# A change to a kernel

A Trainium2 kernel in Tile for eight cores. Each change is traced through the code before it is run; then its result is given, and at the end why.

## The inputs

From the reference program:

~~~python
kernel_name = 'mk_flamingo_gated_d1_seqx_r2_c3399b'
~~~

The reference program's inputs, by name, type and shape, before any split over the cores:

~~~text
x: bfloat16 [4, 1024, 1024]
ctx_2048: bfloat16 [4, 1024, 1024]
g_xattn: bfloat16 [1]
g_ffn: bfloat16 [1]
L0_xattn_Wq: bfloat16 [1024, 1024]
L0_xattn_bq: bfloat16 [1024]
L0_xattn_Wk: bfloat16 [1024, 1024]
L0_xattn_bk: bfloat16 [1024]
L0_xattn_Wv: bfloat16 [1024, 1024]
L0_xattn_bv: bfloat16 [1024]
L0_xattn_Wo: bfloat16 [1024, 1024]
L0_xattn_bo: bfloat16 [1024]
L0_ffn_w_gate: bfloat16 [1024, 64]
L0_ffn_w_shared_up: bfloat16 [1024, 512]
L0_ffn_w_shared_down: bfloat16 [256, 1024]
L0_ffn_w_up: bfloat16 [64, 1024, 256]
L0_ffn_w_down: bfloat16 [64, 128, 1024]
~~~

## The kernel

This version passes the check below. Parts that the changes do not touch are left out, as marked.

~~~python
from contextlib import ExitStack
import numpy as np
import ml_dtypes
import concourse.tile as tile
from concourse import mybir, bass
from concourse.libnrt import PhysicalAddress, get_dma_mask_from_physical, logical_to_physical_core_id
from concourse.kernels.custom_comms.operand import DstId, remote_transfer
GROUPS = [list(range(8))]
F16 = mybir.dt.float16
BF = mybir.dt.bfloat16
F32 = mybir.dt.float32
I32 = mybir.dt.int32
U32 = mybir.dt.uint32
ACT = mybir.ActivationFunctionType
ALU = mybir.AluOpType
AX = mybir.AxisListType
CAP = 512.0
NX = 2
def input_shard_spec():
    s = (None, ("core_b", "hbm"), None)
    w = (("core_a", "core_b", "hbm"), None)
    e = (("core_b", "hbm"), None, None)
    return {"x": s, "ctx_2048": s, "L0_xattn_Wq": w, "L0_xattn_Wk": w, "L0_xattn_Wv": w, "L0_xattn_Wo": w,
            "L0_ffn_w_up": e, "L0_ffn_w_down": e}
def sends(tc, cc, sem, items):
    for arm in tc.SwitchCoreId([mybir.EngineType.Pool], n=128):
        r = arm.logical % 8
        base = arm.logical - r
        ps = arm.pa.phys
        for dst_rank, src, dst in items(r):
            pd = logical_to_physical_core_id(base + dst_rank, arm.node_id_4, trn_type="TRN2")
            pa = PhysicalAddress.from_phys(pd)
            m = get_dma_mask_from_physical(ps, pd)
            cc.remote_dma_fused([remote_transfer(dst_ids=[DstId(rid=pa.rid, pnc=pa.pnc)], dma_engine_mask=m,
                                                 remote_sem=sem.sem, src=src, dst=dst)])
def kernel(tc, ins, outs):
# ... lines 37 to 39 left out
    V, S, G, P = nc.vector, nc.scalar, nc.gpsimd, nc.tensor
    out = outs[0]
    pid = nc.partition_id()
    SQ = nc.sync
# ... lines 44 to 57 left out
    t_io = nc.inline_tensor(np.broadcast_to(np.repeat(np.arange(16), 128)[None], (128, 2048)).astype(f16), name="t_io")
    t_c16 = nc.inline_tensor(c16, name="t_c16")
    t_idbf = nc.inline_tensor(eye.astype(ml_dtypes.bfloat16), name="t_idbf")
    cf = (1025 + np.arange(128, dtype=np.float32))[:, None].copy()
    t_cf = nc.inline_tensor(cf, name="t_cf")
# ... lines 63 to 74 left out
    t_fl = nc.inline_tensor(fl, name="t_fl")
    vd = nc.dram_tensor("vd", [512, 1024], F16)
    rec = [nc.dram_tensor(f"rec{h}", [8, 256, 1024], BF) for h in range(2)]
    xD = [nc.dram_tensor(f"xD{h}", [1024, 1024], F16) for h in range(2)]
    partD = [nc.dram_tensor(f"partD{h}", [3, 128, 2048], F16) for h in range(2)]
    acc = [nc.dram_tensor(f"acc{h}", [1024 + 128, 1024], F16) for h in range(2)]
    st = ExitStack()
    with st:
        cst = st.enter_context(tc.sbuf_pool(name="cst", bufs=1))
        ps = st.enter_context(tc.psum_pool(name="ps", bufs=1))
        big = cst.tile([128, 4 * 8192], BF, name="big")
        mine = [cst.tile([128, 8, 32], F32, name=f"mine{h}") for h in range(2)]
        RTs = [cst.tile([128, 8, 2, 16], F32, name=f"RTs{h}") for h in range(2)]
        idbf = cst.tile([128, 128], BF, name="idbf")
        SQ.dma_start(out=idbf[:], in_=t_idbf[:])
        k16 = cst.tile([128, 1560], F16, name="k16")
# ... lines 91 to 94 left out
        kf = cst.tile([128, 1], F32, name="kf")
        def mm():
            return ps.tile([128, 512], F32, name="pm", tag="mm", bufs=2)
        ev = [0]
        def evac(o, i):
            ev[0] += 1
            if ev[0] % 2:
                V.tensor_copy(o, i)
            else:
                S.copy(o, i)
        x2 = [cst.tile([128, 2, 1024], F32, name=f"x2{h}") for h in range(2)]
        xn2T = [cst.tile([128, 8, 256], F16, name=f"xn2T{h}") for h in range(2)]
        with tc.collective(replica_groups=GROUPS, shared_outs=[big[:]] + [m[:] for m in mine] + [t[:] for t in partD] +
                           [t[:] for t in xD] + [t[:] for t in rec], sems=16) as cc:
            sm_w, sm_rt, sm_x, sm_p, sm_o = cc.sems[0:4], cc.sems[4:6], cc.sems[6:8], cc.sems[8:10], cc.sems[10:12]
            pa = ExitStack()
            qkv = pa.enter_context(tc.sbuf_pool(name="qkv", bufs=1, reuse_waits="tile"))
            pj = pa.enter_context(tc.sbuf_pool(name="pj", bufs=1, reuse_waits="tile"))
            V2 = qkv.tile([128, 64, 128], F16, name="V2")
            Qa = qkv.tile([128, 64, 128], F16, name="Qa")
            Ka = qkv.tile([128, 64, 128], F16, name="Ka")
            scr = V2[:].rearrange("p r m -> p (r m)").bitcast(BF)
            wns = [scr[:, i * 1024:(i + 1) * 1024] for i in range(4)]
            wown = [scr[:, (4 + i) * 1024:(5 + i) * 1024] for i in range(4)]
            bvb = pj.tile([128, 1024], BF, name="bvb")
            bob = pj.tile([128, 1024], BF, name="bob")
            xn2 = [pj.tile([128, 2, 1024], F16, name=f"xn2{h}") for h in range(2)]
            qn = pid // 4
            ct = [pj.tile([128, 2, 1024], BF, name="ct", tag="ct", bufs=1) for h in range(1)]
            xt = [pj.tile([128, 2, 1024], BF, name="xt", tag="xt", bufs=1) for h in range(1)]
            def load_in(t, name, h):
                SQ.dma_start(out=t[:], in_=ins[name][bass.ds(qn + 2 * h, 1)].rearrange("n (p b) c -> p (n b) c", b=2))
            names = ("L0_xattn_Wk", "L0_xattn_Wv", "L0_xattn_Wq", "L0_xattn_Wo")
            SQ.dma_start(out=wns[0], in_=ins[names[0]][:])
            load_in(ct[0], "ctx_2048", 0)
            SQ.dma_start(out=wns[1], in_=ins[names[1]][:])
            load_in(xt[0], "x", 0)
            SQ.dma_start(out=k16[:], in_=t_c16[:])
            for i in (2, 3):
                SQ.dma_start(out=wns[i], in_=ins[names[i]][:])
            for i in range(4):
                tt = ps.tile([128, 8, 128], BF, name="tt", tag="tr", bufs=2)
# ... lines 137 to 142 left out
            wv = [big[:, i * 8192:(i + 1) * 8192].rearrange("p (o c m) -> p o c m", o=8, c=8) for i in range(4)]
            bqk = cst.tile([16, 128], BF, name="bqk")
            SQ.dma_start(out=bqk[0:8], in_=ins["L0_xattn_bq"][:].rearrange("(o p) -> o p", p=128))
            SQ.dma_start(out=bqk[8:16], in_=ins["L0_xattn_bk"][:].rearrange("(o p) -> o p", p=128))
            gtmp = cst.tile([128, 2], BF, name="gtmp")
# ... lines 148 to 154 left out
            tg = cst.tile([128, 2], F32, name="tg")
# ... lines 156 to 160 left out
            bp = ps.tile([128, 16], BF, name="bp", tag="tr", bufs=2)
            P.transpose(bp[:], bqk[:], idbf[0:16, 0:16])
            bqkf = cst.tile([128, 2, 8], F32, name="bqkf")
            V.tensor_copy(bqkf[:].rearrange("p a o -> p (a o)"), bp[:])
            def layernorm(xin, xout, pool):
                stt = pool.tile([128, 2, 6], F32, name="stt", tag="stt", bufs=2)
                mv = pool.tile([128, 2], F32, name="mv", tag="mv", bufs=2)
                for h in range(2):
                    V.bn_stats(stt[:, h], xin[:, h * 512:h * 512 + 512])
                V.bn_aggr(mv[:], stt[:])
                rs = pool.tile([128, 1], F32, name="rs", tag="rs", bufs=2)
                V.tensor_scalar(rs[:], mv[:, 1:2], 1e-5, None, op0=ALU.add)
                S.activation(rs[:], rs[:], ACT.Ln)
                S.activation(rs[:], rs[:], ACT.Exp, scale=-0.5)
                V.tensor_scalar(xout, xin, mv[:, 0:1], rs[:], op0=ALU.subtract, op1=ALU.mult)
            cT, xT = [None, None], [None, None]
            def prep(h):
                if h:
                    ct.append(pj.tile([128, 2, 1024], BF, name="ct", tag="ct", bufs=1))
                    xt.append(pj.tile([128, 2, 1024], BF, name="xt", tag="xt", bufs=1))
                    load_in(ct[1], "ctx_2048", 1)
                    load_in(xt[1], "x", 1)
                cT[h] = pj.tile([128, 8, 256], BF, name="cT", tag="cT", bufs=2)
                for b in range(2):
                    t2 = ps.tile([128, 8, 128], BF, name="t2", tag="tr", bufs=2)
                    for c in range(8):
                        P.transpose(t2[:, c], ct[h][:, b, c * 128:c * 128 + 128], idbf[:])
                    evac(cT[h][:, :, b * 128:b * 128 + 128], t2[:])
                xT[h] = pj.tile([128, 8, 256], F16, name="xTh", tag="xaT", bufs=3)
                for b in range(2):
                    xn = pj.tile([128, 1024], F16, name="xn", tag="nat", bufs=4)
                    layernorm(xt[h][:, b], xn[:], pj)
                    t1 = ps.tile([128, 8, 128], F16, name="t1", tag="tr", bufs=2)
                    for c in range(8):
                        P.transpose(t1[:, c], xn[:, c * 128:c * 128 + 128], id16)
                    evac(xT[h][:, :, b * 128:b * 128 + 128], t1[:])
                for b in range(2):
                    V.scalar_tensor_tensor(x2[h][:, b], bob[:], tg[:, 0:1], xt[h][:, b], op0=ALU.mult, op1=ALU.add)
            def proj_qk(dst, W, src, bi, lo, n):
                for oc in range(8):
                    pm = mm()
                    for c in range(8):
                        P.matmul(pm[:, 0:n], W[:, oc, c], src[:, c], start=c == 0, stop=c == 7)
                    for od in range(2):
                        o = dst[0:64].rearrange("p r (t h) -> p (r t) h", h=16)[:, lo:lo + n, 2 * oc + od]
                        i = pm[od * 64:od * 64 + 64, 0:n]
                        bb = bqkf[od * 64:od * 64 + 64, bi, oc:oc + 1]
                        if od:
                            S.activation(o, i, ACT.Identity, bias=bb)
                        else:
                            V.tensor_scalar(o, i, bb, None, op0=ALU.add)
            def proj(h):
                proj_qk(Ka, wv[0], cT[h][:], 1, h * 256, 256)
                for b2 in range(2):
                    b = 2 * h + b2
                    vs = pj.tile([128, 1024], F16, name="vs", tag="nat", bufs=4)
                    for hf in range(2):
                        pm = mm()
                        for c in range(8):
                            P.matmul(pm[:], cT[h][:, c, b2 * 128:b2 * 128 + 128], wv[1][:, hf * 4:hf * 4 + 4, c, :], start=c == 0, stop=c == 7)
                        V.tensor_tensor(vs[:, hf * 512:hf * 512 + 512], pm[:], bvb[:, hf * 512:hf * 512 + 512], op=ALU.add)
                    SQ.dma_start(out=vd[b * 128:b * 128 + 128, :], in_=vs[:])
                    SQ.dma_start(out=V2[:, b * 16:b * 16 + 16, 0:64],
                                 in_=vd[b * 128:b * 128 + 128, :].rearrange("n (g d) -> (n g) d", d=64).rearrange("(r p) d -> p r d", p=128))
                proj_qk(Qa, wv[2], xT[h][:], 0, h * 256, 256)
                zt = pj.tile([128, 1024], F16, name="zt", tag="zt", bufs=1)
                V.tensor_scalar(zt[:], vs[:], 1e9, None, op0=ALU.is_gt)
                for i in range(9):
                    SQ.dma_start(out=acc[h][i * 128:i * 128 + 128, :], in_=zt[:])
            aTs = []
            def attn(h):
                for b in range(2):
                    g0 = h * 32 + b * 16
                    nmax = pj.tile([128, 16], F32, name="nmax", tag="nmax", bufs=2)
                    for q in range(4):
                        pm = ps.tile([128, 4, 128], F32, name="psc", tag="sc", bufs=2)
                        for j in range(4):
                            g = g0 + q * 4 + j
                            P.matmul(pm[:, j], Qa[0:72, g], Ka[0:72, g], start=True, stop=True)
                        V.tensor_reduce(nmax[:, q * 4:q * 4 + 4], pm[:], axis=AX.X, op=ALU.max, negate=True)
                    nm16 = pj.tile([128, 16], F16, name="nm16", tag="nm16", bufs=2)
                    V.tensor_scalar(nm16[:], nmax[:], 1.0 / 64, None, op0=ALU.mult)
                    tm = ps.tile([16, 128], F16, name="tm", tag="tr", bufs=2)
                    P.transpose(tm[:], nm16[:], id16)
                    nmT = pj.tile([16, 128], F16, name="nmT", tag="nmT", bufs=2)
                    V.tensor_copy(nmT[:], tm[:])
                    SQ.dma_start(out=Qa[72:73, g0:g0 + 16, :], in_=nmT[:])
                aT = pj.tile([128, 8, 256], F16, name="aT", tag="xaT", bufs=3)
                aTs.append(aT)
                for q in range(8):
                    pm = ps.tile([128, 4, 128], F32, name="psc", tag="sc", bufs=2)
                    for j in range(4):
                        g = h * 32 + q * 4 + j
                        P.matmul(pm[:, j], Ka[0:73, g], Qa[0:73, g], start=True, stop=True)
                    pt = pj.tile([128, 4, 128], F16, name="pt", tag="pt", bufs=3)
                    S.activation(pt[:], pm[:], ACT.Exp)
                    pv = ps.tile([128, 4, 128], F32, name="pv", tag="pv", bufs=2)
                    for j in range(4):
                        g = h * 32 + q * 4 + j
                        P.matmul(pv[:, j], V2[:, g], pt[:, j], start=True, stop=True)
                    rl = pj.tile([64, 512], F32, name="rl", tag="rl", bufs=2)
                    S.activation(rl[:], pv[64:128].rearrange("p j m -> p (j m)"), ACT.Ln)
                    S.activation(rl[:], rl[:], ACT.Exp, scale=-1.0)
                    for od in range(2):
                        a = pv[0:64].rearrange("p j (t h) -> p (j t) h", h=16)[:, :, od::2].rearrange("p n h -> p h n")
                        r_ = rl[:].rearrange("p (n h) -> p n h", h=16)[:, :, od::2].rearrange("p n h -> p h n")
                        V.tensor_tensor(aT[od * 64:od * 64 + 64, :, q * 32:q * 32 + 32], a, r_, op=ALU.mult)
            def wo_ln2(h):
                aT = aTs[h]
                for b in range(2):
                    for hf in range(2):
                        pm = mm()
                        for c in range(8):
                            P.matmul(pm[:], aT[:, c, b * 128:b * 128 + 128], wv[3][:, hf * 4:hf * 4 + 4, c, :], start=c == 0, stop=c == 7)
                        sl = x2[h][:, b, hf * 512:hf * 512 + 512]
                        V.scalar_tensor_tensor(sl, pm[:], tg[:, 0:1], sl, op0=ALU.mult, op1=ALU.add)
                    layernorm(x2[h][:, b], xn2[h][:, b], cst)
                    t1 = ps.tile([128, 8, 128], F16, name="t1", tag="tr", bufs=2)
                    for c in range(8):
                        P.transpose(t1[:, c], xn2[h][:, b, c * 128:c * 128 + 128], id16)
                    evac(xn2T[h][:, :, b * 128:b * 128 + 128], t1[:])
            def gate(h):
                for b in range(2):
                    pg = ps.tile([128, 64], F32, name="pg", tag="sc", bufs=2)
                    for c in range(8):
                        P.matmul(pg[:], xn2T[h][:, c, b * 128:b * 128 + 128], wg[:, c], start=c == 0, stop=c == 7)
                    s = cst.tile([128, 64], F32, name="s", tag="s", bufs=2)
                    S.activation(s[:], pg[:], ACT.Exp, scale=-1.0)
                    V.tensor_scalar(s[:], s[:], 1.0, None, op0=ALU.add)
                    V.reciprocal(s[:], s[:])
                    m8 = cst.tile([128, 8], F32, name="m8", tag="m8", bufs=2)
                    V.max(m8[:], s[:])
                    sm = cst.tile([128, 1], F32, name="sm", tag="sm", bufs=2)
                    V.tensor_reduce(sm[:], m8[:, 0:6], axis=AX.X, op=ALU.add)
                    V.reciprocal(sm[:], sm[:])
                    V.memset(m8[:, 6:8], -1.0)
                    rp = cst.tile([128, 64], F32, name="rp", tag="rp", bufs=2)
                    V.match_replace(rp[:], m8[:], s[:], -2.0)
                    V.tensor_scalar(rp[:], rp[:], 0.0, None, op0=ALU.is_lt)
                    V.tensor_scalar(s[:], s[:], sm[:], 1e-30, op0=ALU.mult, op1=ALU.max)
                    for s2 in range(2):
                        V.tensor_tensor(RTs[h][:, s2 * 4:s2 * 4 + 4, b, :], s[:].rearrange("p (q e) -> p q e", q=4),
                                        rp[:].rearrange("p (q e) -> p q e", q=4), op=ALU.mult)
            qr = pid % 4
            base = [cst.tile([128, 16], F32, name=f"base{h}") for h in range(2)]
            def exchange(h):
                cc.remote_dma_broadcast_einops(mine[h][:], RTs[h][:].rearrange("p s b e -> p s (b e)"), remote_sem=sm_rt[h],
                                               rearrange="R p S f -> S p R f")
                cc.wait_inc(sm_rt[h], 16, acquire=[mine[h][:]])
                SQ.dma_start(out=xD[h][bass.ds(qr * 256, 256), :].rearrange("(p b) c -> p (b c)", b=2), in_=xn2[h][:].rearrange("p b c -> p (b c)"))
                def items(r):
                    dst = xD[h][(r % 4) * 256:(r % 4) * 256 + 256, :].rearrange("(p b) c -> p (b c)", b=2)
                    return [(r ^ k, xn2[h][:].rearrange("p b c -> p (b c)"), dst) for k in (1, 2, 3)]
                sends(tc, cc, sm_x[h], items)
                cc.wait_inc(sm_x[h], 48, acquire=[xD[h][:]], expected_ns=6000)
            def shared(h):
                hT = cst.tile([128, 2, 256], F16, name="hT", tag="hT", bufs=2)
                for k in range(2):
                    pm = mm()
                    for y in range(2):
                        for c in range(8):
                            P.matmul(pm[:, y * 256:y * 256 + 256], wsu[:, c, (y * 2 + k) * 128:(y * 2 + k) * 128 + 128], xn2T[h][:, c, :], start=c == 0, stop=c == 7)
                    sg = cst.tile([128, 256], F16, name="sgs", tag="sgs", bufs=2)
                    S.activation(sg[:], pm[:, 256:512], ACT.Silu)
                    V.tensor_tensor(hT[:, k], pm[:, 0:256], sg[:], op=ALU.mult)
                for b in range(2):
                    for hf in range(2):
                        pm = mm()
                        for k in range(2):
                            P.matmul(pm[:], hT[:, k, b * 128:b * 128 + 128], wsd[:, k, hf * 512:hf * 512 + 512], start=k == 0, stop=k == 1)
                        sl = x2[h][:, b, hf * 512:hf * 512 + 512]
                        V.scalar_tensor_tensor(sl, pm[:], tg[:, 1:2], sl, op0=ALU.mult, op1=ALU.add)
            SQ.dma_start(out=kf[:], in_=t_cf[:])
            flg = cst.tile([128, 2], F32, name="flg")
            wg = cst.tile([128, 8, 64], BF, name="wg")
            base_init = V.memset(base[0][:], 0.0)
            prep(0)
            proj(0)
            prep(1)
            attn(0)
            SQ.dma_start(out=flg[:], in_=t_fl[bass.ds(pid, 1), :].to_broadcast([128, 2]))
            SQ.dma_start(out=wg[:], in_=ins["L0_ffn_w_gate"][:].rearrange("(c p) e -> p c e", p=128))
            wo_ln2(0)
            gate(0)
            exchange(0)
            proj(1)
            attn(1)
            wo_ln2(1)
            gate(1)
            exchange(1)
            pa.close()
            mo = st.enter_context(tc.sbuf_pool(name="mo", bufs=1, reuse_waits="tile"))
            wsu = mo.tile([128, 8, 512], BF, name="wsu")
            wsd_t = mo.tile([128, 2, 1024], BF, name="wsd")
            wsd = wsd_t[:]
            SQ.dma_start(out=wsu[:], in_=ins["L0_ffn_w_shared_up"][:].rearrange("(c p) e -> p c e", p=128))
            SQ.dma_start(out=wsd, in_=ins["L0_ffn_w_shared_down"][:].rearrange("(c p) e -> p c e", p=128))
            shared(0)
            WU, WD = [], []
            for e in range(16):
                if e < 8:
                    wt = big[:, 8192 + e * 3072:8192 + (e + 1) * 3072]
                else:
                    wt = mo.tile([128, 3072], BF, name=f"wl{e}")[:]
                WU.append(wt[:, 0:2048].rearrange("p (c m) -> p c m", c=8))
                WD.append(wt[:, 2048:3072])
                SQ.dma_start(out=WU[e], in_=ins["L0_ffn_w_up"][e].rearrange("(c p) m -> p c m", p=128))
                SQ.dma_start(out=WD[e], in_=ins["L0_ffn_w_down"][e])
            scrA = big[:, 0:8192].bitcast(F16)
            AV = scrA[:, 0:4096].rearrange("p (v a m) -> p v a m", v=2, a=16)
            Bh = scrA[:, 4096:6144]
            Bw = Bh.rearrange("p (m b e) -> p b m e", b=16, e=8)
            iorep = scrA[:, 6144:8192].rearrange("p (a m) -> p a m", a=16)
            SQ.dma_start(out=scrA[:, 6144:8192], in_=t_io[:])
            def route(h):
                T = {}
                m3 = mine[h][:]
                mq = mo.tile([128, 4, 2, 16], F32, name="mq", tag="mq", bufs=1)
                mqf = mq[:].rearrange("p r b e -> p r (b e)")
                V.tensor_scalar(mqf, m3[:, 0:4], flg[:, 1:2], None, op0=ALU.mult)
                V.scalar_tensor_tensor(mqf, m3[:, 4:8], flg[:, 0:1], mqf, op0=ALU.mult, op1=ALU.add)
                mk = mo.tile([128, 4, 2, 16], F16, name="mk", tag="mk", bufs=1)
                V.tensor_scalar(mk[:], mq[:], 0.0, None, op0=ALU.is_gt)
                ma = mo.tile([128, 8, 2, 16], F16, name="ma", tag="ma", bufs=1)
                V.tensor_scalar(ma[:].rearrange("p r b e -> p r (b e)"), m3, 0.0, None, op0=ALU.is_gt)
                pc = ps.tile([128, 16, 16], F32, name="pc", tag="sc", bufs=2)
                P.matmul(pc[:].rearrange("p k e -> p (k e)"), ones, ma[:].rearrange("p r b e -> p (r b e)"), start=True, stop=True)
                cl = mo.tile([128, 2, 16], F32, name="cl", tag="cl", bufs=1)
                for q in range(2):
                    V.tensor_reduce(cl[:, q], pc[:, q * 8:q * 8 + 8].rearrange("p k e -> p e k"), axis=AX.X, op=ALU.add)
                if h == 0:
                    V.tensor_tensor(base[1][:], cl[:, 0], cl[:, 1], op=ALU.add)
                bs = mo.tile([128, 16], F32, name="bs", tag="bs", bufs=1)
                V.scalar_tensor_tensor(bs[:], cl[:, 0], flg[:, 0:1], base[h][:], op0=ALU.mult, op1=ALU.add)
                nq = mo.tile([128, 16], F32, name="nq", tag="nq", bufs=1)
                V.tensor_scalar(nq[:], cl[:, 0], flg[:, 1:2], None, op0=ALU.mult)
                V.scalar_tensor_tensor(nq[:], cl[:, 1], flg[:, 0:1], nq[:], op0=ALU.mult, op1=ALU.add)
                ms = mo.tile([128, 4, 16], F16, name="ms", tag="ms", bufs=1)
                V.tensor_tensor(ms[:], mk[:, :, 0], mk[:, :, 1], op=ALU.add)
                pp = ps.tile([128, 4, 16], F32, name="pp", tag="sc", bufs=2)
                P.matmul(pp[:], tri, ms[:], start=True, stop=False)
                for j in range(1, 4):
                    P.matmul(pp[:, j:4], ones, ms[:, 0:4 - j], start=False, stop=j == 3)
                pos = mo.tile([128, 4, 2, 16], F32, name="pos", tag="pos", bufs=1)
                V.tensor_copy(pos[:, :, 0], pp[:])
                V.tensor_tensor(pos[:, :, 1], pp[:], mk[:, :, 0], op=ALU.add)
                ok = mo.tile([128, 8, 16], F32, name="ok", tag="ok", bufs=1)
                w16 = mo.tile([128, 8, 16], F16, name="w16", tag="w16", bufs=1)
                posv = pos[:].rearrange("p r b e -> p (r b) e")
                V.tensor_tensor(ok[:], posv, bs[:].unsqueeze(1).to_broadcast([128, 8, 16]), op=ALU.add)
                V.scalar_tensor_tensor(w16[:].rearrange("p k e -> p (k e)"), ok[:].rearrange("p k e -> p (k e)"), CAP,
                                       mq[:].rearrange("p r b e -> p (r b e)"), op0=ALU.is_lt, op1=ALU.mult)
                p1 = mo.tile([128, 128], F32, name="p1", tag="p1", bufs=1)
                V.scalar_tensor_tensor(p1[:], pos[:].rearrange("p r b e -> p (r b e)"), 1.0, mk[:].rearrange("p r b e -> p (r b e)"),
                                       op0=ALU.add, op1=ALU.mult)
                pi = mo.tile([128, 128], I32, name="pi", tag="pi", bufs=1)
                V.tensor_scalar(pi[:], p1[:], -1.0, None, op0=ALU.add)
                ai = mo.tile([128, 128], I32, name="ai", tag="ai", bufs=1)
                bi = mo.tile([128, 128], I32, name="bi", tag="bi", bufs=1)
                V.tensor_scalar(ai[:], pi[:], 4, None, op0=ALU.arith_shift_right)
                V.tensor_scalar(bi[:], pi[:], 15, None, op0=ALU.bitwise_and)
                af = mo.tile([128, 128], F16, name="af", tag="af", bufs=1)
                bf_ = mo.tile([128, 128], F16, name="bf_", tag="bf_", bufs=1)
# ... lines 424 to 432 left out
                LL = ps.tile([128, 2, 2, 2, 8], F32, name="LL", tag="sc", bufs=2)
                for eg in range(2):
                    L = ps.tile([128, 2, 16, 8], F32, name="L", tag="pv", bufs=2)
# ... lines 436 to 438 left out
                    Lm = mo.tile([128, 2, 16, 8], F16, name="Lm", tag="Lm", bufs=2)
# ... lines 440 to 443 left out
                NT = 16 + NX
                f = mo.tile([128, 2, NT], F32, name="f", tag="f", bufs=2)
                for eg in range(2):
                    V.tensor_copy(f[:, :, eg * 8:eg * 8 + 8], LL[:, eg, :, 0, :])
                fo = mo.tile([128, 2, 16], F32, name="fo", tag="fo", bufs=1)
                for eg in range(2):
                    V.tensor_copy(fo[:, :, eg * 8:eg * 8 + 8], LL[:, eg, :, 1, :])
                xe = mo.tile([128, 16], F32, name="xe", tag="xe", bufs=1)
                V.tensor_scalar(xe[:], nq[:], 128.0, None, op0=ALU.is_gt)
                cs = mo.tile([128, 2, 16], F32, name="cs", tag="cs", bufs=1)
# ... lines 454 to 459 left out
                exn = mo.tile([128, NX], F32, name="exn", tag="exn", bufs=1)
                for xi in range(NX):
                    mx = mo.tile([128, 16], F32, name="mx", tag="mx", bufs=2)
                    V.scalar_tensor_tensor(mx[:], cs[:, cur], float(xi + 1), xe[:], op0=ALU.is_equal, op1=ALU.mult)
                    t_ = mo.tile([128, 3, 16], F32, name="t_", tag="t_", bufs=2)
                    V.tensor_tensor(t_[:, 0:2], fo[:], mx[:].unsqueeze(1).to_broadcast([128, 2, 16]), op=ALU.mult)
                    V.tensor_tensor(t_[:, 2], mx[:], iota, op=ALU.mult)
                    r3 = mo.tile([128, 3], F32, name="r3", tag="r3", bufs=2)
# ... lines 468 to 470 left out
                exi = mo.tile([128, NX], I32, name="exi", tag="exi", bufs=2)
                V.tensor_copy(exi[:], exn[:])
                gi = mo.tile([128, NT], U32, name="gi", tag="gi", bufs=2)
                V.tensor_scalar(gi[:], f[:, 0], -1.0, 0.0, op0=ALU.add, op1=ALU.max)
                si = mo.tile([128, NT], U32, name="si", tag="si", bufs=2)
                z_ = mo.tile([128, NT], F32, name="z_", tag="z_", bufs=1)
# ... lines 477 to 479 left out
            def moe(h, R):
                gi, si, f, exi = R
                tiles = list(range(16)) + [16 + i for i in range(NX)]
                for n, t in enumerate(tiles):
                    if t < 16:
                        wu, wd = WU[t], WD[t]
                    else:
                        xi = t - 16
                        ev_ = SQ.value_load(exi[0:1, xi:xi + 1], min_val=0, max_val=15)
                        wx = wsu[:].rearrange("p c e -> p (c e)")
                        wu = wx[:, 0:2048].rearrange("p (c m) -> p c m", c=8)
                        wd = wx[:, 2048:3072]
                        SQ.dma_start(out=wu, in_=ins["L0_ffn_w_up"][bass.ds(ev_, 1)].rearrange("n (c p) m -> p (n c) m", p=128))
                        SQ.dma_start(out=wd, in_=ins["L0_ffn_w_down"][bass.ds(ev_, 1)].rearrange("n p m -> p (n m)"))
                    xg = mo.tile([128, 1024], F16, name="xg", tag=f"xg{h}", bufs=2)
                    G.indirect_dma_start(out=xg[:], out_offset=None, in_=xD[h][:], in_offset=bass.IndirectOffsetOnAxis(ap=gi[:, t:t + 1], axis=0))
                    tp = ps.tile([128, 8, 128], F16, name="tp", tag="tr", bufs=2)
                    for c in range(8):
                        P.transpose(tp[:, c], xg[:, c * 128:c * 128 + 128], id16)
                    xgT = mo.tile([128, 8, 128], F16, name="xgT", tag="xgT", bufs=3)
                    V.tensor_copy(xgT[:], tp[:])
                    pu = mm()
                    for y in range(2):
                        for c in range(8):
                            P.matmul(pu[:, y * 128:y * 128 + 128], wu[:, c, y * 128:y * 128 + 128], xgT[:, c], start=c == 0, stop=c == 7)
                    sg = mo.tile([128, 128], F16, name="sg", tag="sg", bufs=2)
                    hh = mo.tile([128, 128], F16, name="hh", tag="hh", bufs=2)
                    S.activation(sg[:], pu[:, 0:128], ACT.Silu)
                    V.tensor_tensor(hh[:], pu[:, 128:256], sg[:], op=ALU.mult)
                    y = mo.tile([128, 1024], F16, name="y", tag=f"y{h}", bufs=2)
                    for hf in range(2):
                        pd = ps.tile([128, 512], F32, name="pd", tag="pv", bufs=2)
                        P.matmul(pd[:], hh[:], wd[:, hf * 512:hf * 512 + 512], start=True, stop=True)
                        S.activation(y[:, hf * 512:hf * 512 + 512], pd[:], ACT.Copy, scale=f[:, 1, t:t + 1])
                    G.indirect_dma_start(out=acc[h][:], out_offset=bass.IndirectOffsetOnAxis(ap=si[:, t:t + 1], axis=0),
                                         in_=y[:], in_offset=None, compute_op=ALU.add)
            def ret(h):
                def items(r):
                    o = []
                    for k in (1, 2, 3):
                        d = (r ^ k) % 4
                        o.append((r ^ k, acc[h][d * 256:d * 256 + 256, :].rearrange("(p b) c -> p (b c)", b=2), partD[h][k - 1]))
                    return o
                sends(tc, cc, sm_p[h], items)
                own = mo.tile([128, 2048], F16, name="own", tag="own", bufs=1)
                SQ.dma_start(out=own[:], in_=acc[h][bass.ds(qr * 256, 256), :].rearrange("(p b) c -> p (b c)", b=2))
                cc.wait_inc(sm_p[h], 16 * 3, acquire=[partD[h][:]], expected_ns=6000)
                for i in range(3):
                    t = mo.tile([128, 2048], F16, name="prt", tag="prt", bufs=2)
                    SQ.dma_start(out=t[:], in_=partD[h][i])
                    V.tensor_tensor(own[:], own[:], t[:], op=ALU.add)
                ob = mo.tile([128, 2048], F16, name="ob", tag="prt", bufs=2)[:].bitcast(BF)
                V.scalar_tensor_tensor(ob, own[:], tg[:, 1:2], x2[h][:].rearrange("p b c -> p (b c)"), op0=ALU.mult, op1=ALU.add)
                sends(tc, cc, sm_o[h], lambda r: [(0, ob, rec[h][r].rearrange("(p b) c -> p (b c)", b=2))])
            def final(h):
                with tc.If(pid == 0):
                    cc.wait_inc(sm_o[h], 16 * 4 + 8 * 4, acquire=[rec[h][:]], expected_ns=6000)
                    of = out[:].rearrange("n t c -> (n t) c")
                    for r in range(8):
                        SQ.dma_start(out=of[h * 2048 + r * 256:h * 2048 + r * 256 + 256], in_=rec[h][r])
            R0 = route(0)
            shared(1)
# ... lines 542 to 549 left out
~~~

## The check

Each version is built for the chip and then run in the instruction-level simulator with its race detector on. The run must end, and the outputs must be finite and agree with the reference within bounds. A version can fail by a data race, a semaphore race, a deadlock, NaN or inf, wrong values, a read of memory that it has not written, or a refusal by the build. The simulator fills memory that was never written with NaN and refuses most reads of bytes that still belong to an earlier tile. Tile gives a tile its slot at its first write; tiles of one tag take their slots in the order in which the code first writes them, while other ready work may be reordered; a deadlock over slots is found when the kernel is built.

## Change 1, to the kernel above

~~~diff
--- before.py
+++ after.py
@@ -102,6 +102,7 @@
                 V.tensor_copy(o, i)
             else:
                 S.copy(o, i)
+        rt = st.enter_context(tc.sbuf_pool(name="rt", bufs=1))
         x2 = [cst.tile([128, 2, 1024], F32, name=f"x2{h}") for h in range(2)]
         xn2T = [cst.tile([128, 8, 256], F16, name=f"xn2T{h}") for h in range(2)]
         with tc.collective(replica_groups=GROUPS, shared_outs=[big[:]] + [m[:] for m in mine] + [t[:] for t in partD] +
@@ -114,24 +115,21 @@
             Qa = qkv.tile([128, 64, 128], F16, name="Qa")
             Ka = qkv.tile([128, 64, 128], F16, name="Ka")
             scr = V2[:].rearrange("p r m -> p (r m)").bitcast(BF)
-            wns = [scr[:, i * 1024:(i + 1) * 1024] for i in range(4)]
+            wns = [scr[:, (i % 2) * 1024:(i % 2 + 1) * 1024] for i in range(4)]
             wown = [scr[:, (4 + i) * 1024:(5 + i) * 1024] for i in range(4)]
+            ct = [pj.tile([128, 2, 1024], BF, name="ct", tag="ct", bufs=1) for h in range(1)]
+            xt = [pj.tile([128, 2, 1024], BF, name="xt", tag="xt", bufs=1) for h in range(1)]
+            cT = [pj.tile([128, 8, 256], BF, name="cT", tag="cT", bufs=2) for h in range(2)]
             bvb = pj.tile([128, 1024], BF, name="bvb")
             bob = pj.tile([128, 1024], BF, name="bob")
             xn2 = [pj.tile([128, 2, 1024], F16, name=f"xn2{h}") for h in range(2)]
             qn = pid // 4
-            ct = [pj.tile([128, 2, 1024], BF, name="ct", tag="ct", bufs=1) for h in range(1)]
-            xt = [pj.tile([128, 2, 1024], BF, name="xt", tag="xt", bufs=1) for h in range(1)]
             def load_in(t, name, h):
                 SQ.dma_start(out=t[:], in_=ins[name][bass.ds(qn + 2 * h, 1)].rearrange("n (p b) c -> p (n b) c", b=2))
             names = ("L0_xattn_Wk", "L0_xattn_Wv", "L0_xattn_Wq", "L0_xattn_Wo")
             SQ.dma_start(out=wns[0], in_=ins[names[0]][:])
             load_in(ct[0], "ctx_2048", 0)
             SQ.dma_start(out=wns[1], in_=ins[names[1]][:])
-            load_in(xt[0], "x", 0)
-            SQ.dma_start(out=k16[:], in_=t_c16[:])
-            for i in (2, 3):
-                SQ.dma_start(out=wns[i], in_=ins[names[i]][:])
             for i in range(4):
                 tt = ps.tile([128, 8, 128], BF, name="tt", tag="tr", bufs=2)
                 for c in range(8):
@@ -140,6 +138,12 @@
                 dst = big[:, i * 8192:(i + 1) * 8192].rearrange("p (r f) -> p r f", r=8)
                 cc.remote_dma_broadcast_einops(dst, wown[i], remote_sem=sm_w[i], repeat="R p f -> S p R f")
                 cc.wait_inc(sm_w[i], 16, acquire=[dst])
+                if i == 0:
+                    SQ.dma_start(out=wns[2], in_=ins[names[2]][:])
+                    load_in(xt[0], "x", 0)
+                    SQ.dma_start(out=k16[:], in_=t_c16[:])
+                if i == 1:
+                    SQ.dma_start(out=wns[3], in_=ins[names[3]][:])
             wv = [big[:, i * 8192:(i + 1) * 8192].rearrange("p (o c m) -> p o c m", o=8, c=8) for i in range(4)]
             bqk = cst.tile([16, 128], BF, name="bqk")
             SQ.dma_start(out=bqk[0:8], in_=ins["L0_xattn_bq"][:].rearrange("(o p) -> o p", p=128))
@@ -173,22 +177,21 @@
                 S.activation(rs[:], rs[:], ACT.Ln)
                 S.activation(rs[:], rs[:], ACT.Exp, scale=-0.5)
                 V.tensor_scalar(xout, xin, mv[:, 0:1], rs[:], op0=ALU.subtract, op1=ALU.mult)
-            cT, xT = [None, None], [None, None]
+            xT = [None, None]
             def prep(h):
                 if h:
                     ct.append(pj.tile([128, 2, 1024], BF, name="ct", tag="ct", bufs=1))
                     xt.append(pj.tile([128, 2, 1024], BF, name="xt", tag="xt", bufs=1))
                     load_in(ct[1], "ctx_2048", 1)
                     load_in(xt[1], "x", 1)
-                cT[h] = pj.tile([128, 8, 256], BF, name="cT", tag="cT", bufs=2)
                 for b in range(2):
                     t2 = ps.tile([128, 8, 128], BF, name="t2", tag="tr", bufs=2)
                     for c in range(8):
                         P.transpose(t2[:, c], ct[h][:, b, c * 128:c * 128 + 128], idbf[:])
                     evac(cT[h][:, :, b * 128:b * 128 + 128], t2[:])
-                xT[h] = pj.tile([128, 8, 256], F16, name="xTh", tag="xaT", bufs=3)
-                for b in range(2):
-                    xn = pj.tile([128, 1024], F16, name="xn", tag="nat", bufs=4)
+                xT[h] = pj.tile([128, 8, 256], F16, name="xTh", tag="xaT", bufs=2)
+                for b in range(2):
+                    xn = pj.tile([128, 1024], F16, name="xn", tag="nat", bufs=3)
                     layernorm(xt[h][:, b], xn[:], pj)
                     t1 = ps.tile([128, 8, 128], F16, name="t1", tag="tr", bufs=2)
                     for c in range(8):
@@ -213,7 +216,7 @@
                 proj_qk(Ka, wv[0], cT[h][:], 1, h * 256, 256)
                 for b2 in range(2):
                     b = 2 * h + b2
-                    vs = pj.tile([128, 1024], F16, name="vs", tag="nat", bufs=4)
+                    vs = pj.tile([128, 1024], F16, name="vs", tag="nat", bufs=3)
                     for hf in range(2):
                         pm = mm()
                         for c in range(8):
@@ -223,10 +226,10 @@
                     SQ.dma_start(out=V2[:, b * 16:b * 16 + 16, 0:64],
                                  in_=vd[b * 128:b * 128 + 128, :].rearrange("n (g d) -> (n g) d", d=64).rearrange("(r p) d -> p r d", p=128))
                 proj_qk(Qa, wv[2], xT[h][:], 0, h * 256, 256)
-                zt = pj.tile([128, 1024], F16, name="zt", tag="zt", bufs=1)
-                V.tensor_scalar(zt[:], vs[:], 1e9, None, op0=ALU.is_gt)
+                zt = pj.tile([128, 512], F16, name="zt", tag="zt", bufs=1)
+                V.tensor_scalar(zt[:], vs[:, 0:512], 1e9, None, op0=ALU.is_gt)
                 for i in range(9):
-                    SQ.dma_start(out=acc[h][i * 128:i * 128 + 128, :], in_=zt[:])
+                    SQ.dma_start(out=acc[h][i * 128:i * 128 + 128, :].rearrange("p (a c) -> p a c", a=2), in_=zt[:].unsqueeze(1).to_broadcast([128, 2, 512]))
             aTs = []
             def attn(h):
                 for b in range(2):
@@ -245,14 +248,14 @@
                     nmT = pj.tile([16, 128], F16, name="nmT", tag="nmT", bufs=2)
                     V.tensor_copy(nmT[:], tm[:])
                     SQ.dma_start(out=Qa[72:73, g0:g0 + 16, :], in_=nmT[:])
-                aT = pj.tile([128, 8, 256], F16, name="aT", tag="xaT", bufs=3)
+                aT = pj.tile([128, 8, 256], F16, name="aT", tag="xaT", bufs=2)
                 aTs.append(aT)
                 for q in range(8):
                     pm = ps.tile([128, 4, 128], F32, name="psc", tag="sc", bufs=2)
                     for j in range(4):
                         g = h * 32 + q * 4 + j
                         P.matmul(pm[:, j], Ka[0:73, g], Qa[0:73, g], start=True, stop=True)
-                    pt = pj.tile([128, 4, 128], F16, name="pt", tag="pt", bufs=3)
+                    pt = pj.tile([128, 4, 128], F16, name="pt", tag="pt", bufs=2)
                     S.activation(pt[:], pm[:], ACT.Exp)
                     pv = ps.tile([128, 4, 128], F32, name="pv", tag="pv", bufs=2)
                     for j in range(4):
@@ -330,97 +333,55 @@
                             P.matmul(pm[:], hT[:, k, b * 128:b * 128 + 128], wsd[:, k, hf * 512:hf * 512 + 512], start=k == 0, stop=k == 1)
                         sl = x2[h][:, b, hf * 512:hf * 512 + 512]
                         V.scalar_tensor_tensor(sl, pm[:], tg[:, 1:2], sl, op0=ALU.mult, op1=ALU.add)
-            SQ.dma_start(out=kf[:], in_=t_cf[:])
-            flg = cst.tile([128, 2], F32, name="flg")
-            wg = cst.tile([128, 8, 64], BF, name="wg")
-            base_init = V.memset(base[0][:], 0.0)
-            prep(0)
-            proj(0)
-            prep(1)
-            attn(0)
-            SQ.dma_start(out=flg[:], in_=t_fl[bass.ds(pid, 1), :].to_broadcast([128, 2]))
-            SQ.dma_start(out=wg[:], in_=ins["L0_ffn_w_gate"][:].rearrange("(c p) e -> p c e", p=128))
-            wo_ln2(0)
-            gate(0)
-            exchange(0)
-            proj(1)
-            attn(1)
-            wo_ln2(1)
-            gate(1)
-            exchange(1)
-            pa.close()
-            mo = st.enter_context(tc.sbuf_pool(name="mo", bufs=1, reuse_waits="tile"))
-            wsu = mo.tile([128, 8, 512], BF, name="wsu")
-            wsd_t = mo.tile([128, 2, 1024], BF, name="wsd")
-            wsd = wsd_t[:]
-            SQ.dma_start(out=wsu[:], in_=ins["L0_ffn_w_shared_up"][:].rearrange("(c p) e -> p c e", p=128))
-            SQ.dma_start(out=wsd, in_=ins["L0_ffn_w_shared_down"][:].rearrange("(c p) e -> p c e", p=128))
-            shared(0)
-            WU, WD = [], []
-            for e in range(16):
-                if e < 8:
-                    wt = big[:, 8192 + e * 3072:8192 + (e + 1) * 3072]
-                else:
-                    wt = mo.tile([128, 3072], BF, name=f"wl{e}")[:]
-                WU.append(wt[:, 0:2048].rearrange("p (c m) -> p c m", c=8))
-                WD.append(wt[:, 2048:3072])
-                SQ.dma_start(out=WU[e], in_=ins["L0_ffn_w_up"][e].rearrange("(c p) m -> p c m", p=128))
-                SQ.dma_start(out=WD[e], in_=ins["L0_ffn_w_down"][e])
-            scrA = big[:, 0:8192].bitcast(F16)
-            AV = scrA[:, 0:4096].rearrange("p (v a m) -> p v a m", v=2, a=16)
-            Bh = scrA[:, 4096:6144]
-            Bw = Bh.rearrange("p (m b e) -> p b m e", b=16, e=8)
-            iorep = scrA[:, 6144:8192].rearrange("p (a m) -> p a m", a=16)
-            SQ.dma_start(out=scrA[:, 6144:8192], in_=t_io[:])
             def route(h):
                 T = {}
                 m3 = mine[h][:]
-                mq = mo.tile([128, 4, 2, 16], F32, name="mq", tag="mq", bufs=1)
+                mq = rt.tile([128, 4, 2, 16], F32, name="mq", tag="mq", bufs=1)
                 mqf = mq[:].rearrange("p r b e -> p r (b e)")
                 V.tensor_scalar(mqf, m3[:, 0:4], flg[:, 1:2], None, op0=ALU.mult)
                 V.scalar_tensor_tensor(mqf, m3[:, 4:8], flg[:, 0:1], mqf, op0=ALU.mult, op1=ALU.add)
-                mk = mo.tile([128, 4, 2, 16], F16, name="mk", tag="mk", bufs=1)
+                mk = rt.tile([128, 4, 2, 16], F16, name="mk", tag="mk", bufs=1)
                 V.tensor_scalar(mk[:], mq[:], 0.0, None, op0=ALU.is_gt)
-                ma = mo.tile([128, 8, 2, 16], F16, name="ma", tag="ma", bufs=1)
+                ma = rt.tile([128, 8, 2, 16], F16, name="ma", tag="ma", bufs=1)
                 V.tensor_scalar(ma[:].rearrange("p r b e -> p r (b e)"), m3, 0.0, None, op0=ALU.is_gt)
                 pc = ps.tile([128, 16, 16], F32, name="pc", tag="sc", bufs=2)
                 P.matmul(pc[:].rearrange("p k e -> p (k e)"), ones, ma[:].rearrange("p r b e -> p (r b e)"), start=True, stop=True)
-                cl = mo.tile([128, 2, 16], F32, name="cl", tag="cl", bufs=1)
+                cl = rt.tile([128, 2, 16], F32, name="cl", tag="cl", bufs=1)
                 for q in range(2):
                     V.tensor_reduce(cl[:, q], pc[:, q * 8:q * 8 + 8].rearrange("p k e -> p e k"), axis=AX.X, op=ALU.add)
                 if h == 0:
                     V.tensor_tensor(base[1][:], cl[:, 0], cl[:, 1], op=ALU.add)
-                bs = mo.tile([128, 16], F32, name="bs", tag="bs", bufs=1)
+                bs = rt.tile([128, 16], F32, name="bs", tag="bs", bufs=1)
                 V.scalar_tensor_tensor(bs[:], cl[:, 0], flg[:, 0:1], base[h][:], op0=ALU.mult, op1=ALU.add)
-                nq = mo.tile([128, 16], F32, name="nq", tag="nq", bufs=1)
+                nq = rt.tile([128, 16], F32, name="nq", tag="nq", bufs=1)
                 V.tensor_scalar(nq[:], cl[:, 0], flg[:, 1:2], None, op0=ALU.mult)
                 V.scalar_tensor_tensor(nq[:], cl[:, 1], flg[:, 0:1], nq[:], op0=ALU.mult, op1=ALU.add)
-                ms = mo.tile([128, 4, 16], F16, name="ms", tag="ms", bufs=1)
+                ms = rt.tile([128, 4, 16], F16, name="ms", tag="ms", bufs=1)
                 V.tensor_tensor(ms[:], mk[:, :, 0], mk[:, :, 1], op=ALU.add)
                 pp = ps.tile([128, 4, 16], F32, name="pp", tag="sc", bufs=2)
                 P.matmul(pp[:], tri, ms[:], start=True, stop=False)
                 for j in range(1, 4):
                     P.matmul(pp[:, j:4], ones, ms[:, 0:4 - j], start=False, stop=j == 3)
-                pos = mo.tile([128, 4, 2, 16], F32, name="pos", tag="pos", bufs=1)
+                pos = rt.tile([128, 4, 2, 16], F32, name="pos", tag="pos", bufs=1)
                 V.tensor_copy(pos[:, :, 0], pp[:])
                 V.tensor_tensor(pos[:, :, 1], pp[:], mk[:, :, 0], op=ALU.add)
-                ok = mo.tile([128, 8, 16], F32, name="ok", tag="ok", bufs=1)
-                w16 = mo.tile([128, 8, 16], F16, name="w16", tag="w16", bufs=1)
+                ok = rt.tile([128, 8, 16], F32, name="ok", tag="ok", bufs=1)
+                w16 = rt.tile([128, 8, 16], F16, name="w16", tag="w16", bufs=1)
                 posv = pos[:].rearrange("p r b e -> p (r b) e")
                 V.tensor_tensor(ok[:], posv, bs[:].unsqueeze(1).to_broadcast([128, 8, 16]), op=ALU.add)
                 V.scalar_tensor_tensor(w16[:].rearrange("p k e -> p (k e)"), ok[:].rearrange("p k e -> p (k e)"), CAP,
                                        mq[:].rearrange("p r b e -> p (r b e)"), op0=ALU.is_lt, op1=ALU.mult)
-                p1 = mo.tile([128, 128], F32, name="p1", tag="p1", bufs=1)
+                p1 = rt.tile([128, 128], F32, name="p1", tag="p1", bufs=1)
                 V.scalar_tensor_tensor(p1[:], pos[:].rearrange("p r b e -> p (r b e)"), 1.0, mk[:].rearrange("p r b e -> p (r b e)"),
                                        op0=ALU.add, op1=ALU.mult)
-                pi = mo.tile([128, 128], I32, name="pi", tag="pi", bufs=1)
+                pi = rt.tile([128, 128], I32, name="pi", tag="pi", bufs=1)
                 V.tensor_scalar(pi[:], p1[:], -1.0, None, op0=ALU.add)
-                ai = mo.tile([128, 128], I32, name="ai", tag="ai", bufs=1)
-                bi = mo.tile([128, 128], I32, name="bi", tag="bi", bufs=1)
+                ai = rt.tile([128, 128], I32, name="ai", tag="ai", bufs=1)
+                bi = rt.tile([128, 128], I32, name="bi", tag="bi", bufs=1)
                 V.tensor_scalar(ai[:], pi[:], 4, None, op0=ALU.arith_shift_right)
                 V.tensor_scalar(bi[:], pi[:], 15, None, op0=ALU.bitwise_and)
-                af = mo.tile([128, 128], F16, name="af", tag="af", bufs=1)
-                bf_ = mo.tile([128, 128], F16, name="bf_", tag="bf_", bufs=1)
+                af = rt.tile([128, 128], F16, name="af", tag="af", bufs=1)
+                bf_ = rt.tile([128, 128], F16, name="bf_", tag="bf_", bufs=1)
                 V.tensor_copy(af[:], ai[:])
                 V.tensor_copy(bf_[:], bi[:])
                 afb = af[:].unsqueeze(1).to_broadcast([128, 16, 128])
@@ -436,44 +397,44 @@
                     for k in range(8):
                         o_ = k * 16 + eg * 8
                         P.matmul(L[:], Bh[:, (k * 2 + eg) * 128:(k * 2 + eg) * 128 + 128], AV[:, :, :, o_:o_ + 8], start=k == 0, stop=k == 7)
-                    Lm = mo.tile([128, 2, 16, 8], F16, name="Lm", tag="Lm", bufs=2)
+                    Lm = rt.tile([128, 2, 16, 8], F16, name="Lm", tag="Lm", bufs=2)
                     V.tensor_tensor(Lm[:].rearrange("p v a e -> p (v a) e"), L[:].rearrange("p v a e -> p (v a) e"),
                                     diag.unsqueeze(1).to_broadcast([128, 32, 8]), op=ALU.mult)
                     for a in range(8):
                         P.matmul(LL[:, eg].rearrange("p v h e -> p (v h) e"), selA[:, a], Lm[:, :, a::8, :].rearrange("p v h e -> p (v h) e"), start=a == 0, stop=a == 7)
                 NT = 16 + NX
-                f = mo.tile([128, 2, NT], F32, name="f", tag="f", bufs=2)
+                f = rt.tile([128, 2, NT], F32, name="f", tag="f", bufs=2)
                 for eg in range(2):
                     V.tensor_copy(f[:, :, eg * 8:eg * 8 + 8], LL[:, eg, :, 0, :])
-                fo = mo.tile([128, 2, 16], F32, name="fo", tag="fo", bufs=1)
+                fo = rt.tile([128, 2, 16], F32, name="fo", tag="fo", bufs=1)
                 for eg in range(2):
                     V.tensor_copy(fo[:, :, eg * 8:eg * 8 + 8], LL[:, eg, :, 1, :])
-                xe = mo.tile([128, 16], F32, name="xe", tag="xe", bufs=1)
+                xe = rt.tile([128, 16], F32, name="xe", tag="xe", bufs=1)
                 V.tensor_scalar(xe[:], nq[:], 128.0, None, op0=ALU.is_gt)
-                cs = mo.tile([128, 2, 16], F32, name="cs", tag="cs", bufs=1)
+                cs = rt.tile([128, 2, 16], F32, name="cs", tag="cs", bufs=1)
                 V.tensor_copy(cs[:, 0], xe[:])
                 cur = 0
                 for d in (1, 2, 4, 8):
                     V.tensor_copy(cs[:, 1 - cur, 0:d], cs[:, cur, 0:d])
                     V.tensor_tensor(cs[:, 1 - cur, d:16], cs[:, cur, d:16], cs[:, cur, 0:16 - d], op=ALU.add)
                     cur = 1 - cur
-                exn = mo.tile([128, NX], F32, name="exn", tag="exn", bufs=1)
+                exn = rt.tile([128, NX], F32, name="exn", tag="exn", bufs=1)
                 for xi in range(NX):
-                    mx = mo.tile([128, 16], F32, name="mx", tag="mx", bufs=2)
+                    mx = rt.tile([128, 16], F32, name="mx", tag="mx", bufs=2)
                     V.scalar_tensor_tensor(mx[:], cs[:, cur], float(xi + 1), xe[:], op0=ALU.is_equal, op1=ALU.mult)
-                    t_ = mo.tile([128, 3, 16], F32, name="t_", tag="t_", bufs=2)
+                    t_ = rt.tile([128, 3, 16], F32, name="t_", tag="t_", bufs=2)
                     V.tensor_tensor(t_[:, 0:2], fo[:], mx[:].unsqueeze(1).to_broadcast([128, 2, 16]), op=ALU.mult)
                     V.tensor_tensor(t_[:, 2], mx[:], iota, op=ALU.mult)
-                    r3 = mo.tile([128, 3], F32, name="r3", tag="r3", bufs=2)
+                    r3 = rt.tile([128, 3], F32, name="r3", tag="r3", bufs=2)
                     V.tensor_reduce(r3[:], t_[:], axis=AX.X, op=ALU.add)
                     V.tensor_copy(f[:, :, 16 + xi], r3[:, 0:2])
                     V.tensor_copy(exn[:, xi:xi + 1], r3[:, 2:3])
-                exi = mo.tile([128, NX], I32, name="exi", tag="exi", bufs=2)
+                exi = rt.tile([128, NX], I32, name="exi", tag="exi", bufs=2)
                 V.tensor_copy(exi[:], exn[:])
-                gi = mo.tile([128, NT], U32, name="gi", tag="gi", bufs=2)
+                gi = rt.tile([128, NT], U32, name="gi", tag="gi", bufs=2)
                 V.tensor_scalar(gi[:], f[:, 0], -1.0, 0.0, op0=ALU.add, op1=ALU.max)
-                si = mo.tile([128, NT], U32, name="si", tag="si", bufs=2)
-                z_ = mo.tile([128, NT], F32, name="z_", tag="z_", bufs=1)
+                si = rt.tile([128, NT], U32, name="si", tag="si", bufs=2)
+                z_ = rt.tile([128, NT], F32, name="z_", tag="z_", bufs=1)
                 V.tensor_scalar(z_[:], f[:, 0], 0.0, kf[:, 0:1], op0=ALU.is_equal, op1=ALU.mult)
                 V.scalar_tensor_tensor(si[:], f[:, 0], -1.0, z_[:], op0=ALU.add, op1=ALU.add)
                 return gi, si, f, exi
@@ -537,7 +498,50 @@
                     of = out[:].rearrange("n t c -> (n t) c")
                     for r in range(8):
                         SQ.dma_start(out=of[h * 2048 + r * 256:h * 2048 + r * 256 + 256], in_=rec[h][r])
+            SQ.dma_start(out=kf[:], in_=t_cf[:])
+            flg = cst.tile([128, 2], F32, name="flg")
+            wg = cst.tile([128, 8, 64], BF, name="wg")
+            V.memset(base[0][:], 0.0)
+            scrA = big[:, 0:8192].bitcast(F16)
+            AV = scrA[:, 0:4096].rearrange("p (v a m) -> p v a m", v=2, a=16)
+            Bh = scrA[:, 4096:6144]
+            Bw = Bh.rearrange("p (m b e) -> p b m e", b=16, e=8)
+            iorep = scrA[:, 6144:8192].rearrange("p (a m) -> p a m", a=16)
+            SQ.dma_start(out=scrA[:, 6144:8192], in_=t_io[:])
+            prep(0)
+            proj(0)
+            prep(1)
+            attn(0)
+            SQ.dma_start(out=flg[:], in_=t_fl[bass.ds(pid, 1), :].to_broadcast([128, 2]))
+            SQ.dma_start(out=wg[:], in_=ins["L0_ffn_w_gate"][:].rearrange("(c p) e -> p c e", p=128))
+            wo_ln2(0)
+            gate(0)
+            exchange(0)
+            proj(1)
+            SQ.dma_start(out=scrA[:, 6144:8192], in_=t_io[:])
             R0 = route(0)
+            attn(1)
+            wo_ln2(1)
+            gate(1)
+            exchange(1)
+            pa.close()
+            mo = st.enter_context(tc.sbuf_pool(name="mo", bufs=1, reuse_waits="tile"))
+            WU, WD = [], []
+            for e in range(16):
+                if e < 8:
+                    wt = big[:, 8192 + e * 3072:8192 + (e + 1) * 3072]
+                else:
+                    wt = mo.tile([128, 3072], BF, name=f"wl{e}")[:]
+                WU.append(wt[:, 0:2048].rearrange("p (c m) -> p c m", c=8))
+                WD.append(wt[:, 2048:3072])
+                SQ.dma_start(out=WU[e], in_=ins["L0_ffn_w_up"][e].rearrange("(c p) m -> p c m", p=128))
+                SQ.dma_start(out=WD[e], in_=ins["L0_ffn_w_down"][e])
+            wsu = mo.tile([128, 8, 512], BF, name="wsu")
+            wsd_t = mo.tile([128, 2, 1024], BF, name="wsd")
+            wsd = wsd_t[:]
+            SQ.dma_start(out=wsu[:], in_=ins["L0_ffn_w_shared_up"][:].rearrange("(c p) e -> p c e", p=128))
+            SQ.dma_start(out=wsd, in_=ins["L0_ffn_w_shared_down"][:].rearrange("(c p) e -> p c e", p=128))
+            shared(0)
             shared(1)
             moe(0, R0)
             R1 = route(1)
~~~

### Trace

1. The diff, hunk by hunk.
   - A pool `rt` is opened before `x2`.
   - `wns` folds four 1024-column slices of `scr` into two. `ct`, `xt`, `cT` are created earlier. The loads of `wns[2]`, `wns[3]`, `xt[0]`, `k16` move into the weight loop.
   - `cT` leaves `prep`. Tag `xaT` goes from 3 to 2 bufs, `nat` from 4 to 3, `pt` from 3 to 2.
   - `zt` shrinks to [128, 512] and is broadcast twice into `acc[h]`.
   - `route` tiles move from `mo` to `rt`.
   - The driver moves to the end. `scrA`, `AV`, `Bh`, `iorep` are named before `prep(0)`, with one `t_io` load there and another after `proj(1)`. `route(0)` runs before `attn(1)`. The shared weights are loaded after the experts.

2. Space during the attention phase. `rt` holds: `mq` 512, `mk` 256, `ma` 512, `cl` 128, `bs` 64, `nq` 64, `ms` 128 (1664); `pos` 512, `ok` 512, `w16` 256, `p1` 512 (3456); `pi`, `ai`, `bi` 1536, `af`, `bf_` 512 (5504); `Lm` 1024, `f` 288, `fo` 128, `xe` 64, `cs` 128, `exn` 8 (7144); `mx` 128, `t_` 384, `r3` 24, `exi` 16, `gi` 144, `si` 144, `z_` 72 (8056). The cuts give back 4096 (`xaT`), 2048 (`nat`), 1024 (`zt`), 1024 (`pt`), which is 8192. The phase shrinks by 136 bytes before any padding, and in the later phase the same tiles only change pool. No fault is found in these sums.

3. Is `wns` overwritten while still needed? `wns[2]` occupies columns 0 to 1023, the bytes of `wns[0]`. Its load is written after the i = 0 trip's transposes and before the i = 2 trip; `wns[3]` likewise replaces `wns[1]` after i = 1. The transposes are partly left out, but the tracked write-after-read on `V2` orders each load behind earlier reads, and trips 2 and 3 read after it.

4. Is `k16` or `xt[0]` read before its load? Both are loaded in trip 0, and their printed readers are in `prep` and later. `cT[h]` gets its slot at the `evac` in `prep(h)`, not at the early `tile()` call. Two bufs serve two tiles.

5. Do the smaller tags deadlock? `xaT` first writes run xTh0 (slot 0), xTh1 (slot 1), aT0, aT1. aT0 waits for xTh0, last read by `proj(0)`, which is before `attn(0)`. aT1 needs the slot of aT0, last read by `wo_ln2(0)`, or that of xTh1, last read by `proj(1)`; both are before `attn(1)`. In `nat` the order is xn, xn, vs, then vs over the first xn, whose transposes are done in `prep(0)`; the later xn and vs tiles likewise wait only on earlier code. `pt` with 2 bufs needs only the matmul of two trips before. There is no cycle.

6. Does `zt` still clear `acc`? `vs[:, 0:512]` compared with 1e9 gives zeros for ordinary data. Nine stores each write 128 rows, viewed as [128, 2, 512]; the source has a step of 0 on the middle dimension. The Trainium skill's DMA page allows a source to repeat, and each destination element is named once. 9 × 128 = 1152 rows, the height of `acc`. This one is sound.

7. Who owns the bytes of `scrA` at its first load? `scrA = big[:, 0:8192].bitcast(F16)`, and `wv[0]` is `big[:, 0:8192]` viewed as `p (o c m)`, with o = 8, c = 8, m = 128. Both dtypes are 2 bytes, so `scrA[:, 6144:8192]` is o = 6 and o = 7 of `wv[0]`, the Wk weights. The load before `prep(0)` comes after `cc.wait_inc(sm_w[0], 16, acquire=[dst])`, so the weights have landed, and the load replaces them. Then `proj(0)` calls `proj_qk(Ka, wv[0], ...)`. The dependency tracking makes that matmul wait for the load: the order is safe, but the bytes are wrong.

8. What values are read? `t_io` holds a = 0..15, each repeated 128 times, identical on all partitions. So o = 6, c = 0..7 holds fp16 bits of 0..7, and o = 7 holds those of 8..15. `wv[0]` reads them as bf16. fp16 8.0 is 0x4800, which as bf16 is 2^17; 9.0 is 0x4880, which is 2^18; 15.0 is 0x4B80, which is 2^24. For o = 6, fp16 7.0 is 0x4700, which is 2^15.

9. Follow `proj_qk` by hand. Trips oc = 0 to 5 use intact weights. At oc = 6, the sum includes 2^15 times the sum over 128 partitions of `cT[0]`; with context values of ordinary size that sum is about 10, giving about 3e5. At oc = 7 the last chunk alone gives about 10 × 2^24, or 1.7e8. Both are finite in fp32 PSUM. The next write goes into `Ka`, an F16 tile, through `V.tensor_tensor`'s neighbour here, `V.tensor_scalar(o, i, bb, ...)`, or `S.activation(..., ACT.Identity, ...)`.

10. Correction to step 9: only `V.tensor_scalar` (od = 0) and `S.activation` (od = 1) write `Ka`. fp16 ends at 65504, so heads 12 to 15 receive infinities, with the sign of the row's sum. Since the weights do not vary over m, all 64 channels of such a column hold nearly the same number.

11. Does that spread? `attn(0)` multiplies `Qa[0:72, g]` by `Ka[0:72, g]`. `Qa` comes from intact `wv[2]` and has both signs among its 64 channels, so +inf and -inf add to NaN in the score column. `pt` and `pv` take it up, and `aT`, `x2` and the output follow. If the conversion clamped instead, the values would still be far from the reference.

12. Does the second `t_io` load repair anything? It stands after `proj(1)`, where `wv[0]` is no longer read, and correctly fills `iorep` for `route(0)`. It cannot bring back Wk, which `proj(1)` also reads corrupted.

13. Remaining places. `route(0)` writes `AV` and `Bh` in columns 0 to 6143 of the same region only after `proj(1)`'s reads. `wv[3]` (columns 24576 on) stays intact until `wo_ln2(1)`, and the expert loads into columns 8192 on are written after it. `wsu` and `wsd` are loaded before `shared(0)`. Nothing worse appears; lines 424 to 432 are partly left out.

14. Weighing: the early `t_io` load destroys a quarter of Wk before its first read on every schedule, in an ordered manner, so no race report is due. The first visible effect should be fp16 overflow in `Ka` and NaN in the scores. Plain wrong values come second, if the conversion saturates throughout.

Verdict before the run: it produces NaN or inf (chance of passing: 2 in 100).

### Result

The version produced NaN or inf.

~~~text
concourse.bass_interp.WorkerFailure: Worker process crashed during simulation: 1 (exit code 1), 2 (exit code 1), 3 (exit code 1), 5 (exit code 1), 6 (exit code 1), 7 (exit code 1), 8 (exit code 1)
Worker 1 raised bass_rust.NonfiniteError: Ka_134 has 1792 nonfinite elements, 19.444444444444446%
(The other workers' errors are in this exception's `raised`, and on stderr.)
~~~

## Trying a fix

Steps 7 to 12 found this fault. `Ka_134` is the tile that `proj(0)` fills; 1792 of 9216 elements match 28 of the 32 columns of heads 12 to 15 in one `Ka[0:72, g]`, 64 partitions each. The `t_io` load before `prep(0)` set it off.

~~~diff
--- before.py
+++ after.py
@@ -508,5 +508,4 @@
             Bw = Bh.rearrange("p (m b e) -> p b m e", b=16, e=8)
             iorep = scrA[:, 6144:8192].rearrange("p (a m) -> p a m", a=16)
-            SQ.dma_start(out=scrA[:, 6144:8192], in_=t_io[:])
             prep(0)
             proj(0)
~~~

Without the first `t_io` load, Wk in `big[:, 0:8192]` stays intact through `proj(0)` and `proj(1)`. The remaining load comes after its last reads and before `route(0)`, so `iorep` is still filled. No tile or space is added. The remaining risk is a fault hidden so far in the moved `route(0)` or the smaller tags; the slot orders and the printed reads show none. Chance of passing: 91 in 100.

The patched version passed the check.

The run confirms that the early load was the fault and that no other one stops this version; the patched version was not run on a chip. The patch cures it: Wk stays whole until `proj(1)` has read it, and `iorep` is filled by the load that remains. It gives up only the early copy, whose bytes that load writes anyway. No other printed place needs mending.

## Why change 1 failed

The deciding rule comes from the code: no write may go into bytes whose old content still has readers to come. Tracking orders the accesses, but it cannot keep the content. Before the change, the single `t_io` load stood after `exchange(1)`, past both projections, and that place protected Wk. On a chip the same load would destroy the same weights, so the harm is real; whether it shows there as infinities is not run.

The trace in hindsight. The forecast was right. Steps 7 to 10 decided it: the shared bytes, the bf16 reading, and the overflow in `Ka`. Step 10's claim that only `V.tensor_scalar` and `S.activation` write `Ka` is too wide: it holds inside `proj_qk`, which fills rows 0 to 63, while the matmuls also read rows from 64 on, which lines not printed must fill. Its "heads 12 to 15 receive infinities" holds for most of the slice that the message counts, not for all of it. The result settles the doubt about clamping: the conversion overflowed. Step 11's NaN in the scores was not reached, since the message already names `Ka`. The magnitude "about 10" in step 9 was a guess. Step 3 leans on partly left-out transpose lines; the patched version keeps that order and passed. The trace named no second fault, and the run showed none.

To carry over. When a scratch load is moved earlier and its destination is a view of a larger buffer, work out which named slices share those columns, and find the last read of each before choosing the new position. Ordered accesses do not protect contents that are still needed.
